# Reordered key and value projection jobs in the attention pass, moved context slots, and a batched normalise on GpSimd

A Trainium2 kernel in raw Bass, reviewed for correctness before it was run.

## The reference

~~~python
import numpy as np
import jax
import jax.numpy as jnp
def _softmax(x, axis=-1):
    return jax.nn.softmax(x, axis=axis)
def _gelu(x):
    return jax.nn.gelu(x, approximate=True)
def _silu(x):
    return jax.nn.silu(x)
def _sigmoid(x):
    return jax.nn.sigmoid(x)
def _layernorm(x, axis=-1, eps=1e-05):
    m = jnp.mean(x, axis=axis, keepdims=True)
    v = jnp.var(x, axis=axis, keepdims=True)
    return (x - m) / jnp.sqrt(v + eps)
def _scatter_add(tgt, idx, src, axis=0):
    return tgt.at[idx].add(src)
def _segment_sum(src, seg, n):
    return jax.ops.segment_sum(src, seg, n)
kernel_name = 'mk_xattn_ffn_d1_seqx_r4_2b3bef'
def setup_inputs(seed: int=0):
    np.random.seed(seed)
    _w = jnp.asarray
    def _rec_inputs():
        import jax
        import jax.numpy as jnp
        _rk = jax.random.key(seed)
        x = -0.0003929 + 0.9999 * jax.random.normal(jax.random.fold_in(_rk, 1), (8, 512, 512), jnp.float32)
        _lenS = 512 - jax.random.randint(jax.random.fold_in(_rk, 7), (8,), 0, max(1, 512 // 4) + 1, jnp.int32)
        _lenS2 = 1601 - jax.random.randint(jax.random.fold_in(_rk, 8), (8,), 0, max(1, 1601 // 4) + 1, jnp.int32)
        _ctx_2048P = jax.random.normal(jax.random.fold_in(_rk, 11), (8, 16, 512), jnp.float32)
        _ctx_2048c = jax.random.dirichlet(jax.random.fold_in(_rk, 511), 0.3 * jnp.ones((16,), jnp.float32), (8, 1601))
        _ctx_2048t = jnp.einsum('bsk,bkd->bsd', _ctx_2048c, _ctx_2048P)
        _ctx_2048t = _ctx_2048t * jax.lax.rsqrt(jnp.mean(jnp.square(_ctx_2048t)) + 1e-12) * 0.953939
        ctx_2048 = -0.000514642 + 1.00011 * (_ctx_2048t + 0.3 * jax.random.normal(jax.random.fold_in(_rk, 611), (8, 1601, 512), jnp.float32))
        return (x, ctx_2048)
    x, ctx_2048 = _rec_inputs()
    def _L0_xattn_setup():
        import jax, jax.numpy as jnp
        import numpy as np
        NUM_HEADS = 16
        def _qdq(x):
            s = jnp.maximum(jnp.max(jnp.abs(x), axis=-1, keepdims=True) / 127.0, 1e-08)
            return jnp.clip(jnp.round(x / s), -127.0, 127.0) * s
        key = jax.random.key(seed)
        ks = jax.random.split(key, 8)
        B, N, M, D = (2, 1024, 128, 512)
        w_std = 0.02
        return {'x': jax.random.normal(ks[0], (B, N, D), jnp.float32), 'cond': jax.random.normal(ks[1], (B, M, D), jnp.float32), 'wq': jax.random.normal(ks[2], (D, D), jnp.float32) * w_std, 'bq': jax.random.normal(ks[3], (D,), jnp.float32) * w_std, 'wkv': jax.random.normal(ks[4], (2 * D, D), jnp.float32) * w_std, 'bkv': jax.random.normal(ks[5], (2 * D,), jnp.float32) * w_std, 'wp': jax.random.normal(ks[6], (D, D), jnp.float32) * w_std, 'bp': jax.random.normal(ks[7], (D,), jnp.float32) * w_std}
    _L0_xattn_all = _L0_xattn_setup()
    _L0_xattn_in = {k: v for k, v in _L0_xattn_all.items() if k in ('wq', 'bq', 'wkv', 'bkv', 'wp', 'bp')}
    del _L0_xattn_all
    def _L0_ffn_setup():
        import jax, jax.numpy as jnp
        import numpy as np
        B, S, D = (4, 512, 512)
        E, K, M = (8, 2, 256)
        key = jax.random.key(seed)
        k0, k1, k2, k3, k4 = jax.random.split(key, 5)
        d_scale = D ** (-0.5)
        m_scale = M ** (-0.5)
        return {'x': jax.random.normal(k0, (B, S, D), jnp.float32), 'w_gate': jax.random.normal(k1, (D, E), jnp.float32) * d_scale, 'wi_0': jax.random.normal(k2, (E, D, M), jnp.float32) * d_scale, 'wi_1': jax.random.normal(k3, (E, D, M), jnp.float32) * d_scale, 'wo': jax.random.normal(k4, (E, M, D), jnp.float32) * m_scale}
    _L0_ffn_all = _L0_ffn_setup()
    _L0_ffn_in = {k: v for k, v in _L0_ffn_all.items() if k in ('w_gate', 'wi_0', 'wi_1', 'wo')}
    del _L0_ffn_all
    return {'x': x, 'ctx_2048': ctx_2048, 'L0_xattn_wq': _L0_xattn_in['wq'], 'L0_xattn_bq': _L0_xattn_in['bq'], 'L0_xattn_wkv': _L0_xattn_in['wkv'], 'L0_xattn_bkv': _L0_xattn_in['bkv'], 'L0_xattn_wp': _L0_xattn_in['wp'], 'L0_xattn_bp': _L0_xattn_in['bp'], 'L0_ffn_w_gate': _L0_ffn_in['w_gate'], 'L0_ffn_wi_0': _L0_ffn_in['wi_0'], 'L0_ffn_wi_1': _L0_ffn_in['wi_1'], 'L0_ffn_wo': _L0_ffn_in['wo']}
def reference(x, ctx_2048, L0_xattn_wq, L0_xattn_bq, L0_xattn_wkv, L0_xattn_bkv, L0_xattn_wp, L0_xattn_bp, L0_ffn_w_gate, L0_ffn_wi_0, L0_ffn_wi_1, L0_ffn_wo):
    import jax
    import jax.numpy as jnp
    def _L0_xattn_ref(x, cond, wq, bq, wkv, bkv, wp, bp):
        import jax, jax.numpy as jnp
        import numpy as np
        NUM_HEADS = 16
        def _qdq(x):
            s = jnp.maximum(jnp.max(jnp.abs(x), axis=-1, keepdims=True) / 127.0, 1e-08)
            return jnp.clip(jnp.round(x / s), -127.0, 127.0) * s
        B, N, C = x.shape
        M = cond.shape[1]
        H = NUM_HEADS
        Dh = C // H
        q = _qdq(x) @ _qdq(wq).T + bq
        kv = cond @ wkv.T + bkv
        k, v = jnp.split(kv, 2, axis=-1)
        q = q.reshape(B, N, H, Dh)
        k = k.reshape(B, M, H, Dh)
        v = v.reshape(B, M, H, Dh)
        scale = 1.0 / np.sqrt(Dh)
        attn = jax.nn.softmax(jnp.einsum('bnhd,bmhd->bhnm', q, k) * scale, axis=-1)
        o = jnp.einsum('bhnm,bmhd->bnhd', attn, v).reshape(B, N, C)
        out = _qdq(o) @ _qdq(wp).T + bp
        return out
    def _L0_ffn_ref(x, w_gate, wi_0, wi_1, wo):
        import jax, jax.numpy as jnp
        import numpy as np
        B, S, D = (4, 512, 512)
        E, K, M = (8, 2, 256)
        b, s, d = x.shape
        e = w_gate.shape[1]
        xf = x.reshape(-1, d)
        logits = jnp.dot(xf, w_gate)
        top_logits, top_idx = jax.lax.top_k(logits, K)
        weights = jax.nn.softmax(top_logits, axis=-1)
        flat_idx = top_idx.reshape(-1)
        sort_order = jnp.argsort(flat_idx)
        token_ids = sort_order // K
        sorted_x = jnp.take(xf, token_ids, axis=0)
        group_sizes = jnp.bincount(flat_idx, length=E).astype(jnp.int32)
        h0 = jax.lax.ragged_dot(sorted_x, wi_0, group_sizes)
        h1 = jax.lax.ragged_dot(sorted_x, wi_1, group_sizes)
        inter = jax.nn.silu(h0) * h1
        out_sorted = jax.lax.ragged_dot(inter, wo, group_sizes)
        unsort = jnp.argsort(sort_order)
        out = jnp.take(out_sorted, unsort, axis=0).reshape(-1, K, d)
        out = jnp.einsum('tkd,tk->td', out, weights)
        return out.reshape(b, s, d)
    x = x + _L0_xattn_ref(_layernorm(x, axis=-1), ctx_2048, L0_xattn_wq, L0_xattn_bq, L0_xattn_wkv, L0_xattn_bkv, L0_xattn_wp, L0_xattn_bp)
    x = x + _L0_ffn_ref(_layernorm(x, axis=-1), L0_ffn_w_gate, L0_ffn_wi_0, L0_ffn_wi_1, L0_ffn_wo)
    return x
_drawn_inputs = setup_inputs
def setup_inputs(seed=0):
    import zlib
    import numpy as np
    out = dict(_drawn_inputs(seed))
    spreads = {}
    factors = {'L0_xattn_bq': 38.053}
    for name, (base, spread) in spreads.items():
        noise = np.random.default_rng([zlib.crc32(name.encode()), seed]).standard_normal(out[name].shape)
        drawn = base * np.exp(spread * noise) if base else spread * noise
        out[name] = jnp.asarray(drawn.astype(out[name].dtype))
    for name, factor in factors.items():
        out[name] = (out[name] * factor).astype(out[name].dtype)
    return out
~~~

## The kernel before

This version passed the check below.

Parts that the change does not touch are left out, as marked.

~~~python
import itertools
from contextlib import ExitStack, contextmanager
import concourse.bass as bass
from concourse import mybir
F32 = mybir.dt.float32
F16 = mybir.dt.float16
BF16 = mybir.dt.bfloat16
I32 = mybir.dt.int32
U32 = mybir.dt.uint32
ALU = mybir.AluOpType
ACT = mybir.ActivationFunctionType
AX = mybir.AxisListType
P = 128
B, N, C = 8, 512, 512
M = 1601
H, DH = 16, 32
E, TOPK, FF = 8, 2, 256
CC = C // P
QT = N // P
HB = P // DH
NBLK = H // HB
KT = -(-M // P)
TAIL = M - (KT - 1) * P
VC = 2 * DH + 1
WSCALE = 64.0
EPS = 1e-5
ROUND = 12582912.0
QMAX = 127.0
@contextmanager
def phase(nc):
    with ExitStack() as held:
        sems = []
        def sem(name):
            sems.append(held.enter_context(nc.semaphore(name)))
# ... lines 35 to 47 left out
def sbuf(nc, held, name, shape, dt):
    return held.enter_context(nc.sbuf_tensor(name, shape, dt))
def banks(nc, held, names, dt=F32):
    n = 512 if dt == F32 else 1024
    return [held.enter_context(nc.psum_tensor(x, [P, n], dt)) for x in names]
# ... lines 53 to 131 left out
            for c in range(CC):
                sp.dma_start(raw[:, c, :], wkv_t[c * P:(c + 1) * P, :]).then_inc(loaded, 16)
        @block.vector
        def _(dve):
            dve.wait_ge(loaded, 16 * CC)
            for c in range(CC):
                dve.tensor_scalar(wkv[:, 0, c, :], raw[:, c, :], WSCALE, None, ALU.mult).then_inc(high, 1)
            for c in range(CC):
                dve.wait_ge(high, c + 1)
                dve.scalar_tensor_tensor(out=wkv[:, 1, c, :], in0=raw[:, c, :], scalar=WSCALE,
                                         in1=wkv[:, 0, c, :], op0=ALU.mult, op1=ALU.subtract)
def inverse_std(dve, done, var, std, rstd, tmp):
    done(dve.reciprocal(rstd, std))
    done(dve.tensor_tensor(tmp, rstd, rstd, ALU.mult))
    done(dve.scalar_tensor_tensor(out=tmp, in0=var, scalar=EPS, in1=tmp, op0=ALU.add, op1=ALU.mult))
    done(dve.tensor_scalar(tmp, tmp, -0.5, 1.5, ALU.mult, ALU.add))
    done(dve.tensor_tensor(rstd, rstd, tmp, ALU.mult))
ROUNDS = 4
TERMS = 3
GROUP = 2
GROUPS = -(-KT // GROUP)
SLOTS = HB * GROUPS
UNITS = B * NBLK
LAST = UNITS * SLOTS
LAG = 3
NP = 4
KEY_CUTS = [0, 512, 896, 1280, M]
RANGE_TILES = [range(KEY_CUTS[r] // P, -(-KEY_CUTS[r + 1] // P)) for r in range(4)]
STACK_CUTS = [0, KEY_CUTS[3], M]
LATE_GROUP = KEY_CUTS[3] // (GROUP * P)
NRAW = 4
BANKS = 3
SUM_LOW, SUM_HIGH = 0.5, float(2 ** 20)
OUT_HIGH = 1e30
TT = B * N // P
TILES = 72
assert TILES * P >= B * N * TOPK + E * (P - 1)
def group_tiles(g):
    return range(GROUP * g, min(GROUP * g + GROUP, KT))
def rows_of(kt):
    return P if kt < KT - 1 else TAIL
def steps_of(job):
    kind, _, r = job
    width = KEY_CUTS[r + 1] - KEY_CUTS[r] if kind == "k" else P
    return [width] * (TERMS * CC * (1 if kind == "k" else len(RANGE_TILES[r])))
OUT_SLOTS = dict(load=-6, bias=-2, round=0, ints=3, turn=6, stats=22)
OUT_SLOTS_END = dict(load=0, bias=4, round=0, ints=1, turn=2, stats=8)
NORM_SLOTS = dict(centre=0, high=1, low=2, xn_turn=7, xn_store=6)
NORM_SLOTS_END = dict(centre=0, high=1, low=2, xn_turn=3, xn_store=3)
QUANT_SLOTS = dict(q_round=0, q_ints=3, q_turn=6)
QUANT_SLOTS_FIRST = dict(q_round=0, q_ints=1, q_turn=2)
FOLLOWS = {
    "gate": dict(logits=1), "project": dict(y=1, x2=2, x2_store=8), "turn": dict(turned=1, project=4),
    "xn_turn": dict(xn_copy=1, gate=4), "q_turn": dict(q_turned=1), "q_project": dict(q_u=1, q_high=4, q_low=5, q_store=8),
}
FOLLOWS_END = {
    "gate": dict(logits=1), "project": dict(y=1, x2=2, x2_store=3), "turn": dict(turned=1, project=2),
    "xn_turn": dict(xn_copy=1, gate=2), "q_turn": dict(q_turned=1), "q_project": dict(q_u=1, q_high=2, q_low=3, q_store=5),
}
FIRST, END = -48, LAST + 48
class Plan:
    def __init__(self):
        self.table = {}
        for b in range(B):
            at = (NBLK * (b - 1)) * SLOTS if b else FIRST
            main = b > 0
            self.put("q_load", b, 0, at)
            self.put("q_aggregate", b, 0, at + (14 if main else 12))
            self.put("q_norm", b, 0, at + (15 if main else 12))
            self.put("q_scales", b, 0, at + (34 if main else 18))
            self.put("sx_store", b, 0, at + (36 if main else 18))
            self.put("sx_load", b, 0, at + (43 if main else 19))
            for m in range(QT):
                self.put("q_stats", b, m, at + (6 + 2 * m if main else 8 + m))
                self.put("q_centre", b, m, at + (24 + 2 * m if main else 13 + m))
                self.put("q_amax", b, m, at + (27 + 2 * m if main else 14 + m))
                for name, d in (QUANT_SLOTS if main else QUANT_SLOTS_FIRST).items():
                    self.put(name, b, m, at + d + (36 + 12 * m if main else 19 + 2 * m))
            for kb in range(NBLK):
                self.put("q_project", b, kb, at + (82 + 4 * kb if main else 30 + 2 * kb))
            at = NBLK * (b + 1) * SLOTS
            main = b + 1 < B
            self.put("scales", b, 0, at + (26 if main else 10))
            self.put("aggregate", b, 0, at + (88 if main else 29))
            self.put("norm", b, 0, at + (88 if main else 29))
            for m in range(QT):
                self.put("amax", b, m, at + (18 + 2 * m if main else 6 + m))
                for name, d in (OUT_SLOTS if main else OUT_SLOTS_END).items():
                    self.put(name, b, m, at + d + (28 + 12 * m if main else 11 + 3 * m))
                for name, d in (NORM_SLOTS if main else NORM_SLOTS_END).items():
                    self.put(name, b, m, at + d + (100 + 8 * m if main else 30 + 3 * m))
            for r in range(4):
                for c in range(CC):
                    at = (NBLK * b - 2) * SLOTS + 12 + 7 * r + (0, 2, 3, 5)[c] if b else FIRST + 6 + 2 * (CC * r + c)
                    self.put("context", b, CC * r + c, at)
                    self.put("context_load", b, CC * r + c, at - 6 if b else FIRST)
        slices = {}
        self.end = {}
        for u in range(UNITS):
            new = [(kind, u, r) for r in range(4) for kind in "kv"]
            if u == 0:
                for job in new:
                    at = FIRST + 18 + 6 * job[2] + (2 if job[0] == "v" else 0)
                    slices.setdefault(at, []).extend((job, m) for m in range(len(steps_of(job))))
                    self.end[job] = at
                continue
            at = (u - 1) * SLOTS
            load = [len(group_tiles(s % GROUPS)) for s in range(SLOTS)]
            total = sum(sum(steps_of(job)) for job in new)
            slot_end = [sum(load[:s + 1]) * total / sum(load) for s in range(SLOTS)]
            spent = 0
            for job in new:
                for m, step in enumerate(steps_of(job)):
                    spent += step
                    s = at + min(sum(e < spent - 0.5 for e in slot_end), SLOTS - 1)
                    slices.setdefault(s, []).append((job, m))
                self.end[job] = s
        for job, s in self.end.items():
            self.put(job[0] + "_ends", job[1], job[2], s + 1)
            if job[0] == "k" and job[2] >= 2:
                self.put("stack", job[1], job[2] - 2, s + 3)
        for v in range(UNITS):
            self.put("normalise", v, 0, (v + 1) * SLOTS + (16 if v % NBLK == 2 else 5))
            self.put("queries", v, 0, (v - 1) * SLOTS + 16 if v else -4)
        self.work, self.bank, self.turn, self.finish = {}, {}, {}, {}
        free_from, count = [FIRST] * BANKS, [0] * BANKS
        waiting, alone_until = [], FIRST
        def start(job, until):
            n = min(range(BANKS), key=lambda n: free_from[n])
            self.bank[job], self.turn[job] = n, count[n]
            count[n] += 1
            free_from[n] = until
        for s in range(FIRST, END):
            inside = 0 <= s < LAST
            for job, m in slices.get(s, []):
# ... lines 267 to 270 left out
                if m == len(steps_of(job)) - 1:
                    self.finish[job] = len(self.finish) + 1
            for kind in FOLLOWS:
                waiting += [(kind, b, m) for b, m in self.at(kind, s)]
            while waiting and min(free_from) <= s and (not inside or alone_until <= s):
                job = waiting.pop(0)
# ... lines 277 to 283 left out
    def put(self, name, b, m, s):
        assert FIRST <= s < END, (name, b, m, s)
        self.table.setdefault((name, s), []).append((b, m))
    def at(self, name, s):
        return self.table.get((name, s), [])
def attention_pass(nc, k, t):
    plan = Plan()
    with phase(nc) as (block, sem):
        scores, shifted, lows, used = (sem("a_" + x) for x in ("scores", "exp", "lows", "used"))
        projected, highs = sem("a_projected"), sem("a_highs")
        free = [sem(f"a_free{n}") for n in range(BANKS)]
        keys_in = [[sem(f"a_keys_in{h}{n}") for n in range(2)] for h in range(2)]
# ... lines 296 to 328 left out
        def _(sp):
            def load_queries(v):
                sp.wait_ge(q_out[v % 2], 32 * (v // 2 + 1))
                if v >= 2:
                    sp.wait_ge(scores, SLOTS * (v - 1))
                b, kb = v // NBLK, v % NBLK
                for s in range(TERMS):
                    sp.dma_start(t["q_stack"][v % 2][s * DH:(s + 1) * DH, :, :],
                                 t["q_t"][1 if s == 2 else 0, kb, :, b * N:(b + 1) * N]
                                 .rearrange("(j d) n -> d j n", d=DH)).then_inc(queries_in[v % 2], 16)
            def stack_keys(u, h):
                wait_freed(sp, ("k", u, 2 + h))
                a, e = STACK_CUTS[h], STACK_CUTS[h + 1]
                for j in range(HB):
                    for s in range(TERMS):
                        sp.dma_start(t["k_stack"][u % 2][s * DH:(s + 1) * DH, j, a:e],
                                     t["k_parts"][j * DH:(j + 1) * DH, s % 2, a:e]).then_inc(keys_in[h][u % 2], 16)
            def load_context(b, n):
                p = b * 4 * CC + n
# ... lines 348 to 351 left out
                sp.dma_start(t["ctx_raw"][p % NRAW][:, 0:e - a],
                             t["ctx_t"][b, c * P:(c + 1) * P, a:e]).then_inc(ctx_in[p % NRAW], 16)
            for s in range(FIRST, END):
                for b, _ in plan.at("q_load", s):
                    if b >= 1:
                        for n in range(2):
                            sp.wait_ge(q_out[n], 32 * (NBLK // 2) * b)
                    sp.dma_start(t["xm"][:, :, :],
                                 t["x"][b * N:(b + 1) * N, :].rearrange("(t p) c -> p t c", p=P)).then_inc(q_in, 16)
# ... lines 361 to 371 left out
                for b, _ in plan.at("sx_load", s):
                    sp.wait_ge(sx_out, 16 * (b + 1))
                    if b >= 1:
                        wait_freed(sp, ("q_project", b - 1, NBLK - 1))
                    sp.dma_start(t["sx_row"][:, :],
                                 t["sx"][b * N:(b + 1) * N][None, :].to_broadcast([P, N])).then_inc(sx_in, 16)
                for b, kb in plan.at("q_store", s):
                    i = b * NBLK + kb
                    sp.wait_ge(q_low, i + 1)
                    sp.dma_start(t["q_t"][:, kb, :, b * N:(b + 1) * N].rearrange("s p n -> p s n"),
# ... lines 382 to 399 left out
        def _(pe):
            def do_scores(s):
                v, j, g = s // SLOTS, s % SLOTS // GROUPS, s % GROUPS
                if s >= 2:
                    pe.wait_ge(shifted, s - 1)
                if s % SLOTS == 0:
                    pe.wait_ge(keys_in[0][v % 2], 16 * TERMS * HB * (v // 2 + 1))
                    pe.wait_ge(queries_in[v % 2], 16 * TERMS * (v // 2 + 1))
                if s % SLOTS == LATE_GROUP:
                    pe.wait_ge(keys_in[1][v % 2], 16 * TERMS * HB * (v // 2 + 1))
                for n, kt in enumerate(group_tiles(g)):
                    r = rows_of(kt)
                    mm = pe.matmul(t["ps_s"][s % 2][0:r, n * N:(n + 1) * N],
                                   t["k_stack"][v % 2][0:TERMS * DH, j, kt * P:kt * P + r],
                                   t["q_stack"][v % 2][0:TERMS * DH, j, :], start=True, stop=True)
                mm.then_inc(scores, 1)
            def begin(job):
                if plan.turn[job] >= 1:
                    pe.wait_ge(freed(job), plan.turn[job])
            def project_keys(job, m):
                _, u, r = job
                c, term = m // TERMS, m % TERMS
                w_part, x_part = (0, 0, 1)[term], (0, 1, 0)[term]
                c0, a, e = u % NBLK * P, KEY_CUTS[r], KEY_CUTS[r + 1]
                if m == 0:
                    begin(job)
                    pe.wait_ge(ctx_split, CC * (4 * (u // NBLK) + r + 1))
                mm = pe.matmul(bank(job)[:, 0:e - a], t["wkv"][:, w_part, c, c0:c0 + P], t["ctx"][:, x_part, c, a:e],
                               start=(m == 0), stop=(m == TERMS * CC - 1))
                if m == TERMS * CC - 1:
                    mm.then_inc(projected, 1)
            def project_values(job, m):
                _, u, r = job
                n, m = m // (TERMS * CC), m % (TERMS * CC)
                kt = RANGE_TILES[r][n]
                c0 = C + u % NBLK * P
                c, term = m // TERMS, m % TERMS
                w_part, x_part = (0, 0, 1)[term], (0, 1, 0)[term]
# ... lines 438 to 498 left out
            def do_values(s):
                v, j, g = s // SLOTS, s % SLOTS // GROUPS, s % GROUPS
                head = s // GROUPS
                pe.wait_ge(lows, s + 1)
# ... lines 503 to 505 left out
                for n, kt in enumerate(group_tiles(g)):
                    r = rows_of(kt)
                    if j == 0 and kt * P in KEY_CUTS:
                        wait_freed(pe, ("v", v, KEY_CUTS.index(kt * P)))
                    val = t["v"][v % 2][0:r, kt, j, :]
                    for low, part in enumerate((p_high, t["p_low"][s % NP])):
# ... lines 512 to 516 left out
                mm.then_inc(used, 1)
            for s in range(FIRST, END):
                if 0 <= s < LAST:
                    do_scores(s)
# ... lines 521 to 540 left out
        def _(act):
            def exponentials(s):
# ... lines 543 to 548 left out
                act.activation(t["p"][s % NP][0:r, 0:len(tiles) * N], t["ps_s"][s % 2][0:r, 0:len(tiles) * N],
                               ACT.Exp, scale=float(DH) ** -0.5 / WSCALE).then_inc(shifted, 1)
            def keys_high(u, r):
                a, e = KEY_CUTS[r], KEY_CUTS[r + 1]
                wait_matmuls(act, ("k", u, r))
                if u >= 1 and r == 0:
                    act.wait_ge(keys_in[0][(u - 1) % 2], 16 * TERMS * HB * ((u - 1) // 2 + 1))
                if u >= 1 and r == 3:
                    act.wait_ge(keys_in[1][(u - 1) % 2], 16 * TERMS * HB * ((u - 1) // 2 + 1))
                act.activation(t["k_parts"][:, 0, a:e], bank(("k", u, r))[:, 0:e - a], ACT.Identity,
                               bias=t["bk"][:, u % NBLK:u % NBLK + 1]).then_inc(highs, 1)
            def values_high(u, r):
                tiles = RANGE_TILES[r]
                wait_matmuls(act, ("v", u, r))
                if u >= 2 and r == 0:
                    act.wait_ge(used, SLOTS * (u - 1))
                act.copy(t["v"][u % 2][:, tiles[0]:tiles[-1] + 1, :, :].rearrange("p t h c -> p (t h) c")[:, :, 0:DH],
                         bank(("v", u, r))[:, 0:len(tiles) * P].rearrange("p (t d) -> p t d", d=DH)).then_inc(highs, 1)
            def copy_out(head):
                v, j = head // HB, head % HB
                act.wait_ge(used, GROUPS * (head + 1))
                if j == 0 and v >= 2:
# ... lines 571 to 573 left out
            def context_high(b, n):
# ... lines 575 to 578 left out
                if b >= 1 and c == 0:
                    wait_matmuls(act, ("v", NBLK * b - 1, r))
                act.copy(t["ctx"][:, 0, c, a:e], t["ctx_raw"][p % NRAW][:, 0:e - a]).then_inc(ctx_high, 1)
            for s in range(FIRST, END):
                if s > LAG and (s - LAG) % GROUPS == 0 and s <= LAST + LAG:
                    copy_out((s - LAG) // GROUPS - 1)
# ... lines 585 to 603 left out
                for b, m in plan.at("q_turned", s):
                    job = ("q_turn", b, m)
                    wait_matmuls(act, job)
                    if b >= 1 and m == 0:
                        wait_matmuls(act, ("q_project", b - 1, NBLK - 1))
                    act.copy(t["xq_t"][:, :, m * P:(m + 1) * P],
                             bank(job)[:, :].bitcast(BF16)[:, 0:C].rearrange("p (c n) -> p c n", c=CC)).then_inc(freed(job), 1)
                for b, kb in plan.at("q_high", s):
                    i = b * NBLK + kb
                    wait_freed(act, ("q_project", b, kb))
                    if i >= 2:
# ... lines 615 to 637 left out
                for b, m in plan.at("high", s):
                    i = b * QT + m
                    act.wait_ge(centred, i + 1)
                    if i >= 2:
                        act.wait_ge(xn_out[i % 2], 16 * (i // 2))
                        wait_matmuls(act, ("xn_turn", (i - 2) // QT, (i - 2) % QT))
                    act.activation(t["xn_parts"][i % 2][:, 0, :], t["o_full"][b % 2][:, m, :], ACT.Identity,
                                   scale=t["rstd"][:, m:m + 1]).then_inc(xn_high, 1)
                for b, m in plan.at("xn_copy", s):
                    i = b * QT + m
                    job = ("xn_turn", b, m)
                    wait_matmuls(act, job)
                    if i >= 2:
                        wait_matmuls(act, ("gate", (i - 2) // QT, (i - 2) % QT))
                    act.copy(t["xn_t"][i % 2][:, :, :, :].rearrange("p s c n -> p (s c n)"),
                             bank(job)[:, :].bitcast(F16)).then_inc(freed(job), 1)
        @block.vector
        def _(dve):
            done = Steps(dve, dve_step)
            def low_probabilities(s):
                g = s % GROUPS
                tiles = group_tiles(g)
                r, n = rows_of(tiles[-1]), len(tiles) * N
                dve.wait_ge(shifted, s + 1)
                full = t["p"][s % NP][0:r, 0:n]
                high = full.bitcast(BF16).rearrange("p (n two) -> p n two", two=2)[:, :, 1]
                dve.tensor_tensor(t["p_low"][s % NP][0:r, 0:n], full, high, ALU.subtract).then_inc(lows, 1)
            def keys_low(u, r):
                job = ("k", u, r)
                a, e = KEY_CUTS[r], KEY_CUTS[r + 1]
                dve.wait_ge(highs, 8 * u + 2 * r + 1)
                dve.scalar_tensor_tensor(out=t["k_parts"][:, 1, a:e], in0=bank(job)[:, 0:e - a],
                                         scalar=t["bk"][:, u % NBLK:u % NBLK + 1], in1=t["k_parts"][:, 0, a:e],
                                         op0=ALU.add, op1=ALU.subtract).then_inc(freed(job), 1)
            def values_low(u, r):
                job = ("v", u, r)
                tiles = RANGE_TILES[r]
                v = t["v"][u % 2][:, tiles[0]:tiles[-1] + 1, :, :].rearrange("p t h c -> p (t h) c")
                dve.wait_ge(highs, 8 * u + 2 * r + 2)
                dve.tensor_tensor(v[:, :, DH:2 * DH],
                                  bank(job)[:, 0:len(tiles) * P].rearrange("p (t d) -> p t d", d=DH),
                                  v[:, :, 0:DH], ALU.subtract).then_inc(freed(job), 1)
            def invert(v):
                dve.wait_ge(out_copied, HB * (v + 1))
                dve.reciprocal(t["o_inv"][:, v, :, :], t["o_sums"][v % 2][:, :, :, 2 * DH]).then_inc(inverted, 1)
            def guess_inverse(var, v, rstd):
                done(dve.tensor_scalar(v, var, EPS, None, ALU.add))
                return dve.tensor_scalar(rstd.bitcast(I32), v.bitcast(I32), -0.5, float(0x5F3759DF), ALU.mult, ALU.add)
            dve.memset(t["ctx"][:, :, :, M:KT * P], 0.0).then_inc(padded, 1)
            dve.memset(t["unround"][:, :], -ROUND)
            for n in range(2):
                last = dve.memset(t["v"][n][:, :, :, 2 * DH], WSCALE)
            done(last)
            for s in range(FIRST, END):
                if 0 <= s < LAST:
                    low_probabilities(s)
                for u, r in plan.at("k_ends", s):
                    keys_low(u, r)
                for u, r in plan.at("v_ends", s):
                    values_low(u, r)
                if s > LAG + 2 and (s - LAG - 2) % SLOTS == 0 and s <= LAST + LAG + 2:
                    invert((s - LAG - 2) // SLOTS - 1)
                for b, n in plan.at("context", s):
                    if b == 0:
                        context_low(dve, b, n)
                for b, m in plan.at("q_stats", s):
                    dve.wait_ge(q_in, 16 * (b + 1))
                    done(dve.bn_stats(t["st"][:, m, :], t["xm"][:, m, :]))
                for b, _ in plan.at("q_aggregate", s):
# ... lines 707 to 738 left out
                for b, kb in plan.at("q_low", s):
                    i = b * NBLK + kb
                    dve.wait_ge(q_high, i + 1)
                    dve.scalar_tensor_tensor(out=t["q_parts"][i % 2][:, 1, :], in0=t["xm"][:, kb, :],
                                             scalar=t["bq"][:, kb:kb + 1], in1=t["q_parts"][i % 2][:, 0, :],
                                             op0=ALU.add, op1=ALU.subtract).then_inc(q_low, 1)
                for b, m in plan.at("amax", s):
                    dve.wait_ge(out_ready, NBLK * (b + 1))
                    done(dve.tensor_reduce(t["o_amax"][:, m:m + 1], t["o_full"][b % 2][:, m, :], AX.X, ALU.max,
                                           apply_absolute_value=True))
# ... lines 749 to 764 left out
                    mv = t["moments"][:, b * QT:(b + 1) * QT, :]
                    for m in range(QT):
                        last = dve.bn_aggr(mv[:, m, :], t["st"][:, QT + m, :])
                    done(last)
                    if b >= 1:
                        dve.wait_ge(xn_high, b * QT)
                    guess_inverse(mv[:, :, 1], t["var"][:, :], t["rstd"][:, :]).then_inc(measured, 1)
                for b, m in plan.at("low", s):
                    i = b * QT + m
                    dve.wait_ge(rooted, b + 1)
                    dve.wait_ge(xn_high, i + 1)
                    dve.scalar_tensor_tensor(out=t["xn_parts"][i % 2][:, 1, :], in0=t["o_full"][b % 2][:, m, :],
                                             scalar=t["rstd"][:, m:m + 1], in1=t["xn_parts"][i % 2][:, 0, :],
                                             op0=ALU.mult, op1=ALU.subtract).then_inc(xn_low, 1)
                for b, m in plan.at("logits", s):
                    job = ("gate", b, m)
                    wait_matmuls(dve, job)
                    dve.tensor_reduce(t["logits"][:, b * QT + m, :],
                                      bank(job)[:, 0:2 * E].rearrange("p (two e) -> p e two", two=2), AX.X,
                                      ALU.add).then_inc(freed(job), 1)
        @block.gpsimd
        def _(pool):
            out_done = Steps(pool, out_step)
            def normalise(v):
                b, kb = v // NBLK, v % NBLK
                sums, out = t["o_sums"][v % 2], t["o_full"][b % 2][:, :, kb * P:(kb + 1) * P]
                heads = out.rearrange("p q (j d) -> p j q d", d=DH)
                pool.wait_ge(out_copied, HB * (v + 1))
                if kb == 0 and b >= 2:
                    pool.wait_ge(xn_low, QT * (b - 1))
                for j in range(HB):
                    last = pool.tensor_tensor(heads[:, j], sums[:, j, :, 0:DH], sums[:, j, :, DH:2 * DH], ALU.add)
                out_done(last)
                pool.wait_ge(inverted, v + 1)
                for j in range(HB):
                    last = pool.tensor_tensor(heads[:, j], heads[:, j],
                                              t["o_inv"][:, v, j, :, None].to_broadcast([P, QT, DH]), ALU.mult)
                out_done(last)
                pool.tensor_tensor(out, out, t["bv_row"][:, None, kb * P:(kb + 1) * P].to_broadcast([P, QT, P]),
                                   ALU.add).then_inc(out_ready, 1)
            def inverse_std(v, rstd):
                r = t["rstd_tmp"][:, :]
                for n in range(3):
                    out_done(pool.tensor_tensor(r, rstd, rstd, ALU.mult))
                    out_done(pool.tensor_tensor(r, r, v, ALU.mult))
                    out_done(pool.tensor_scalar(r, r, -0.5, 1.5, ALU.mult, ALU.add))
                    last = pool.tensor_tensor(rstd, rstd, r, ALU.mult)
                    if n < 2:
                        out_done(last)
                return last
            for s in range(FIRST, END):
                for b, n in plan.at("context", s):
                    if b >= 1:
                        context_low(pool, b, n)
                for b, _ in plan.at("q_norm", s):
                    pool.wait_ge(q_measured, b + 1)
                    if b >= 1:
                        pool.wait_ge(q_centred, b * QT)
                        pool.wait_ge(q_scaled, 2 * b)
                    out_done(pool.tensor_scalar(t["q_nmean"][:, :], t["q_mv"][:, :, 0], -1.0, None, ALU.mult))
                    inverse_std(t["q_var"][:, :], t["q_rstd"][:, :]).then_inc(q_rooted, 1)
                for b, _ in plan.at("norm", s):
                    mv = t["moments"][:, b * QT:(b + 1) * QT, :]
                    pool.wait_ge(measured, b + 1)
                    if b >= 1:
                        pool.wait_ge(xn_low, b * QT)
                    out_done(pool.tensor_scalar(t["nmean"][:, :], mv[:, :, 0], -1.0, None, ALU.mult))
                    inverse_std(t["var"][:, :], t["rstd"][:, :]).then_inc(rooted, 1)
                for v, _ in plan.at("normalise", s):
# ... lines 834 to 845 left out
def attention(nc, k, t):
    with ExitStack() as held:
# ... lines 848 to 850 left out
        t["ctx_raw"] = [sb(f"ctx_raw{n}", [P, 512]) for n in range(NRAW)]
        t["v"] = [sb(f"v{n}", [P, KT, HB, VC], F16) for n in range(2)]
        t["k_stack"] = [sb(f"k_stack{n}", [TERMS * DH, HB, M], F16) for n in range(2)]
        t["k_parts"] = sb("k_parts", [P, 2, M], F16)
        t["p"] = [sb(f"p{n}", [P, GROUP * N]) for n in range(NP)]
        t["p_low"] = [sb(f"p_low{n}", [P, GROUP * N], F16) for n in range(NP)]
        t["q_stack"] = [sb(f"q_stack{n}", [TERMS * DH, HB, N], F16) for n in range(2)]
        t["o_sums"] = [sb(f"o_sums{n}", [P, HB, QT, VC]) for n in range(2)]
        t["o_full"] = [sb(f"o_full{n}", [P, QT, C]) for n in range(2)]
        t["oq"], t["oq_t"] = sb("oq", [P, C], BF16), sb("oq_t", [P, CC, P], BF16)
# ... lines 861 to 870 left out
        t["ps_s"] = [held.enter_context(nc.psum_tensor(f"ps_s{n}", [P, GROUP * N], F32)) for n in range(2)]
# ... lines 872 to 874 left out
def judge_range(nc, k, t):
    with ExitStack() as held, phase(nc) as (block, sem):
        sb = lambda name, shape: sbuf(nc, held, "j_" + name, shape, F32)
        fine, finite = sb("fine", [P, UNITS * HB * QT]), sb("finite", [P, TT])
        worst, fit = sb("worst", [P, 2]), sb("fit", [P, 1])
        ps = banks(nc, held, ["j_ps"])[0]
        step, ready, summed = sem("j_step"), sem("j_ready"), sem("j_summed")
        @block.vector
        def _(dve):
            done = Steps(dve, step)
            inv = t["o_inv"][:, :, :, :].rearrange("p u j q -> p (u j q)")
            means = t["moments"][:, :, 0]
            dve.tensor_scalar(fine[:, :], inv, 1.0 / (SUM_HIGH * WSCALE), None, ALU.is_ge)
# ... lines 888 to 901 left out
def attention_with_maximum(nc, k, t):
    ROUNDS = [range(0, 8), range(8, KT)]
    with ExitStack() as held:
# ... lines 905 to 917 left out
        ps_s = held.enter_context(nc.psum_tensor("g_ps_s", [P, 2048], F32))
        ps_t = held.enter_context(nc.psum_tensor("g_ps_t", [P, 1024], F32))
        ps_p, ps_o = banks(nc, held, ["g_ps_p", "g_ps_o"])
        with nc.Fori(0, B) as b, nc.Fori(0, NBLK) as kb, phase(nc) as (block, sem):
# ... lines 922 to 926 left out
            STEPS = [(j, n) for j in range(HB) for n in range(QT)]
            scale = float(DH) ** -0.5
            @block.sync
            def _(sp):
# ... lines 931 to 933 left out
                with nc.allow_non_contiguous_dma(reason="one bias for each partition"):
                    sp.dma_start(bk[:, :], t["bkv"][bass.ds(kb * P, P)].rearrange("(p a) -> p a", a=1)).then_inc(loaded, 16)
                sp.dma_start(bv[:, :], t["bkv"][bass.ds(kb * P + C, P)][None, :].to_broadcast([P, P])).then_inc(loaded, 16)
                with nc.allow_non_contiguous_dma(reason="one bias for each partition"):
                    sp.dma_start(bq[:, :], t["bq_in"][bass.ds(kb * P, P)].rearrange("(p a) -> p a", a=1)).then_inc(loaded, 16)
# ... lines 939 to 943 left out
            def _(pe):
# ... lines 945 to 960 left out
                for i, (j, n) in enumerate(STEPS):
                    if i > 0:
                        pe.wait_ge(raised, i)
                    for a in range(0, M, 512):
                        e = min(a + 512, M)
                        last = pe.matmul(ps_s[:, a:e], q_t[j * DH:(j + 1) * DH, n * P:(n + 1) * P],
                                         k_t[j * DH:(j + 1) * DH, a:e], start=True, stop=True)
                    last.then_inc(scored, 1)
                    pe.wait_ge(raised, i + 1)
# ... lines 970 to 979 left out
                    for kt in range(KT):
                        r = rows_of(kt)
                        last = pe.matmul(ps_o[:, 0:DH], prob_t[0:r, kt, :], v[0:r, kt, j * DH:(j + 1) * DH],
                                         start=(kt == 0), stop=(kt == KT - 1))
                    last.then_inc(weighed, 1)
# ... lines 985 to 1031 left out
def project_outputs(nc, k, t):
    with ExitStack() as held:
# ... lines 1034 to 1048 left out
        with nc.Fori(0, B // ROUNDS) as i, phase(nc) as (block, sem):
# ... lines 1050 to 1079 left out
            def _(pool):
                def add_bias(n):
                    pool.wait_ge(x_in[n % 2], 16 * (n // 2 + 1))
                    pool.tensor_tensor(xin[n % 2][:, :, :], xin[n % 2][:, :, :],
                                       t["bp_row"][:, None, :].to_broadcast([P, QT, C]), ALU.add).then_inc(biased, 1)
                add_bias(0)
                for n in range(ROUNDS):
# ... lines 1087 to 1224 left out
PIECES = 3
MB = FF // P
def route(nc, k, t):
    with ExitStack() as held, phase(nc) as (block, sem):
# ... lines 1229 to 1296 left out
        def _(act):
# ... lines 1298 to 1303 left out
            act.copy(lane[:, :, :], lane_i[:, :, :].to_broadcast([P, P, TT]))
            act.copy(number[:, :, :], number_i[:, :, :].to_broadcast([P, TILES, TT])).then_inc(spread, 1)
            act.wait_ge(gap_ready, 1)
            act.activation(ratio[:, :], gap[:, :], ACT.Exp, scale=1.0 / WSCALE).then_inc(ratio_ready, 1)
# ... lines 1308 to 1435 left out
NX = 4
NY = 4
# ... lines 1438 to 1573 left out
def combine(nc, t):
    with ExitStack() as held, phase(nc) as (block, sem):
        NB = 4
# ... lines 1577 to 1609 left out
def program(nc, x, ctx_t, wq, bq, wkv_t, bkv, wp, bp, w_gate, wi_0, wi_1, w_out, out):
# ... lines 1611 to 1622 left out
    ):
        t[name] = nc.dram_tensor("d_" + name, shape, dt).ap()
    with ExitStack() as held:
# ... lines 1626 to 1632 left out
        with ExitStack() as outputs:
# ... lines 1634 to 1637 left out
            with ExitStack() as early:
# ... lines 1639 to 1642 left out
                with ExitStack() as first, phase(nc) as (block, sem):
# ... lines 1644 to 1646 left out
                    def _(sp):
                        sp.dma_start(t["bp_row"][:, :], bp[None, :].to_broadcast([P, C])).then_inc(rows_in, 16)
                        sp.dma_start(t["bv_row"][:, :], bkv[C:2 * C][None, :].to_broadcast([P, C])).then_inc(rows_in, 16)
                        sp.dma_start(gate_raw[:, :, :], w_gate.rearrange("(c p) e -> p c e", p=P)).then_inc(rows_in, 16)
                        with nc.allow_non_contiguous_dma(reason="one bias for each partition"):
# ... lines 1652 to 1678 left out
        t["res_in"] = held.enter_context(nc.semaphore("res_in"))
        run_experts(nc, k, t)
        combine(nc, t)
def kernel(**inputs):
# ... lines 1683 to 1692 left out
    for name, axes in order:
        a = _np.ascontiguousarray(_np.transpose(_np.asarray(inputs[name]), axes))
        arrays[f"in_{name}_dram"] = a
        args.append(nc.dram_tensor(f"in_{name}_dram", a.shape, _mybir.dt.from_np(a.dtype), kind="ExternalInput").ap())
    args.append(nc.dram_tensor("out_0_dram", (B, N, C), F32, kind="ExternalOutput").ap())
# ... lines 1698 to 1701 left out
~~~

## The change

The projections of the next unit are issued as k0, k1, v0, k2, v1, k3, v2, v3 instead of strict key/value pairs, so that the key stacks are ready several slots before the scores need them. `JOB_ORDER` drives both the plan and the counts that the Vector engine waits for on `highs`, and the context conversions move two slots later to follow the later value jobs. On GpSimd, the per-head loops in `normalise` become one add and one multiply over all four heads.

~~~diff
--- before.py
+++ after.py
@@ -158,8 +158,9 @@
 KEY_CUTS = [0, 512, 896, 1280, M]
 RANGE_TILES = [range(KEY_CUTS[r] // P, -(-KEY_CUTS[r + 1] // P)) for r in range(4)]
 STACK_CUTS = [0, KEY_CUTS[3], M]
 LATE_GROUP = KEY_CUTS[3] // (GROUP * P)
+JOB_ORDER = [("k", 0), ("k", 1), ("v", 0), ("k", 2), ("v", 1), ("k", 3), ("v", 2), ("v", 3)]
 NRAW = 4
 BANKS = 3
 SUM_LOW, SUM_HIGH = 0.5, float(2 ** 20)
 OUT_HIGH = 1e30
@@ -221,18 +222,18 @@
                 for name, d in (NORM_SLOTS if main else NORM_SLOTS_END).items():
                     self.put(name, b, m, at + d + (100 + 8 * m if main else 30 + 3 * m))
             for r in range(4):
                 for c in range(CC):
-                    at = (NBLK * b - 2) * SLOTS + 12 + 7 * r + (0, 2, 3, 5)[c] if b else FIRST + 6 + 2 * (CC * r + c)
+                    at = (NBLK * b - 2) * SLOTS + 14 + 7 * r + (0, 2, 3, 5)[c] if b else FIRST + 6 + 2 * (CC * r + c)
                     self.put("context", b, CC * r + c, at)
                     self.put("context_load", b, CC * r + c, at - 6 if b else FIRST)
         slices = {}
         self.end = {}
         for u in range(UNITS):
-            new = [(kind, u, r) for r in range(4) for kind in "kv"]
+            new = [(kind, u, r) for kind, r in JOB_ORDER]
             if u == 0:
                 for job in new:
-                    at = FIRST + 18 + 6 * job[2] + (2 if job[0] == "v" else 0)
+                    at = FIRST + 18 + (0, 6, 8, 12, 14, 18, 20, 22)[new.index(job)]
                     slices.setdefault(at, []).extend((job, m) for m in range(len(steps_of(job))))
                     self.end[job] = at
                 continue
             at = (u - 1) * SLOTS
@@ -664,17 +665,17 @@
                 dve.tensor_tensor(t["p_low"][s % NP][0:r, 0:n], full, high, ALU.subtract).then_inc(lows, 1)
             def keys_low(u, r):
                 job = ("k", u, r)
                 a, e = KEY_CUTS[r], KEY_CUTS[r + 1]
-                dve.wait_ge(highs, 8 * u + 2 * r + 1)
+                dve.wait_ge(highs, 8 * u + JOB_ORDER.index(("k", r)) + 1)
                 dve.scalar_tensor_tensor(out=t["k_parts"][:, 1, a:e], in0=bank(job)[:, 0:e - a],
                                          scalar=t["bk"][:, u % NBLK:u % NBLK + 1], in1=t["k_parts"][:, 0, a:e],
                                          op0=ALU.add, op1=ALU.subtract).then_inc(freed(job), 1)
             def values_low(u, r):
                 job = ("v", u, r)
                 tiles = RANGE_TILES[r]
                 v = t["v"][u % 2][:, tiles[0]:tiles[-1] + 1, :, :].rearrange("p t h c -> p (t h) c")
-                dve.wait_ge(highs, 8 * u + 2 * r + 2)
+                dve.wait_ge(highs, 8 * u + JOB_ORDER.index(("v", r)) + 1)
                 dve.tensor_tensor(v[:, :, DH:2 * DH],
                                   bank(job)[:, 0:len(tiles) * P].rearrange("p (t d) -> p t d", d=DH),
                                   v[:, :, 0:DH], ALU.subtract).then_inc(freed(job), 1)
             def invert(v):
@@ -791,16 +792,12 @@
                 heads = out.rearrange("p q (j d) -> p j q d", d=DH)
                 pool.wait_ge(out_copied, HB * (v + 1))
                 if kb == 0 and b >= 2:
                     pool.wait_ge(xn_low, QT * (b - 1))
-                for j in range(HB):
-                    last = pool.tensor_tensor(heads[:, j], sums[:, j, :, 0:DH], sums[:, j, :, DH:2 * DH], ALU.add)
-                out_done(last)
+                out_done(pool.tensor_tensor(heads, sums[:, :, :, 0:DH], sums[:, :, :, DH:2 * DH], ALU.add))
                 pool.wait_ge(inverted, v + 1)
-                for j in range(HB):
-                    last = pool.tensor_tensor(heads[:, j], heads[:, j],
-                                              t["o_inv"][:, v, j, :, None].to_broadcast([P, QT, DH]), ALU.mult)
-                out_done(last)
+                out_done(pool.tensor_tensor(heads, heads, t["o_inv"][:, v, :, :, None].to_broadcast([P, HB, QT, DH]),
+                                            ALU.mult))
                 pool.tensor_tensor(out, out, t["bv_row"][:, None, kb * P:(kb + 1) * P].to_broadcast([P, QT, P]),
                                    ALU.add).then_inc(out_ready, 1)
             def inverse_std(v, rstd):
                 r = t["rstd_tmp"][:, :]
~~~

## The check

The check is the build for the chip, then a run in the instruction-level simulator with its race detector on. The run must end, and the outputs must be finite and agree with the reference within bounds. The ways it can end:

A. it passes
B. a data race: two accesses to the same memory (SBUF, PSUM or DRAM) that nothing orders, a PSUM bank conflict among them
C. a semaphore race: a wait that different increments can meet, or an increment or clear that is not ordered with a wait and can change what the wait sees
D. deadlock or hang: instructions wait on each other for ever, whether the build finds the cycle, the simulator stops, or the run times out
E. NaN or inf turns up in an output or on the way
F. wrong values: finite, but they differ from the reference by more than the check allows
G. a read of memory that was never written or still holds another tile's data, or an access out of bounds
H. the build refuses the kernel: no space, an operand or instruction that the hardware rules do not allow, or a check of the builder such as low-precision accumulation
I. the chip stops the program with an error

## The review, before the run

**Job slots.** Summing `steps_of` gives 6144 for k0 and v0, 3852 for k3 and 4608 for the other five, 39180 in all. The 52 tile loads of a unit carry 753.5 each. The jobs then end at relative slots k0 4, k1 7, v0 11, k2 15, v1 18, k3 21, v2 24, v3 27. No two ends share a slot. For unit 0 the ends are FIRST+18, 24, 26, 30, 32, 36, 38, 40, also distinct and in `JOB_ORDER`.

**`highs`.** ACT increments it once per job, at the `k_ends` or `v_ends` slot. With distinct slots the eight increments of a unit arrive in `JOB_ORDER`, so `8 * u + JOB_ORDER.index(...) + 1` names the right one. The old `2 * r + 1` and `2 * r + 2` are replaced in both users shown. Safe.

**`k_parts` (one buffer).** Key jobs still run r = 0, 1, 2, 3. `keys_high` waits for the previous unit's first stack at r = 0, which covers r = 1 and 2, and for the second stack at r = 3. `stack_keys` waits for k2 or k3 to be freed. The Vector engine reaches that point after k0 and k1. Safe.

**`k_stack`.** The stacks are issued at relative slots 18 and 24. The last scores of unit u-2 precede the k2 and k3 matmuls in PE order, and the freed wait carries that ordering to SP. Safe.

**`v`.** v0 is still the first value job, so its `act.wait_ge(used, SLOTS * (u - 1))` protects the later ranges. v3 still ends in slot 27, is freed in slot 28 and is first read by PE at slot 36 (kt = 10, lag 3). Safe.

**`ctx`.** Before overwriting range r, `context_high` waits for `("v", NBLK * b - 1, r)`. Every v_r still follows k_r, so that wait covers the key reads too. It also means that k_r's `ctx_split` wait serves v_r. Value jobs end at 11, 18, 24, 27, and context conversion begins at 14, 21, 28, 35 and ends at 19, 26, 33, 40. The next unit's key jobs begin at 28, 32, 39, 46. Each conversion therefore lies after its last reader and before its first consumer, with no cycle. `context_load` stays six slots ahead, one slot after its raw buffer's earlier conversion. Safe.

**PSUM banks.** A bank whose release comes after PE's claim in program order would hang: the Vector engine starts each slot with `low_probabilities(s)`, which needs that slot's scores. Every job lasts at least three slots, so two projections overlap only at a boundary, leaving a third bank for the other work. Unit 0's starts, merged with `q_turn` at 21–27 and `q_project` at 30–36, also fit three banks. The planner lines that set `until` and `alone_until` are not shown, so this place deserves the least trust.

**Delayed work.** SP waits on its own stores: `q_store` for kb 0 falls at 90 plus delay, and `queries` at 100. The next `q_load` is at 112, against 102 plus delay. Work items are nominally about four slots apart, so a ten-slot delay is implausible.

**Normalise.** All operands are [P, 4, 4, 32]. Output steps are 32, 512, 1; sums steps are 260, 65, 1; `o_inv` steps are 4, 1, 0. That is three free dimensions beyond the partition. The Trainium skill's SBUF page says partitions come from dim 0 alone and later dims are element steps. Its DVE scalar-operand page describes a layout of three 3-D patterns, which these operands fit. The in-place multiply reads and writes identical addresses. `out_done` is still called twice, and `inverted` is awaited before `o_inv` is read. Each add and multiply is the same as before, so rounding is unchanged.

**Uninitialised reads.** The padded context columns and the `WSCALE` column of `v` keep their memsets.

A 89%, B 2%, C 1%, D 4%, E 0.5%, F 1%, G 0.5%, H 1.5%, I 0.5%.

Forecast: A

## The result

The version passed the check. It also gave the right result on a Trainium2 chip.

## An earlier try

An earlier version of this change deadlocked:

~~~text
DeadlockException: Deadlock detected!
simulate(): machine quiescent with 32 timeline(s) still parked — deadlock:
  core 0 I-2107: parked on DeviceAcquire { device: Engine { engine: PE, component: WAIT_STAGE }, role: OTHER, parts: DeviceParts { mask: 65535, mode: 0 } }
  core 0 I-2107: parked on SemWait { wait: SyncWait { sync_type: semaphore, id: 138, ant_name: Some("a_ctx_split"), wait_mode: sem_ge_imm, wait_value: Some(16), wait_reg: None }, receive_overhead_ns: 29 }
  core 0 I-2108: parked on DeviceAcquire { device: Engine { engine: PE, component: WAIT_STAGE }, role: OTHER, parts: DeviceParts { mask: 65535, mode: 0 } }
  core 0 I-2109: parked on DeviceAcquire { device: Engine { engine: PE, component: WAIT_STAGE }, role: OTHER, parts: DeviceParts { mask: 65535, mode: 0 } }
  core 0 I-2110: parked on DeviceAcquire { device: Engine { engine: PE, component: WAIT_STAGE }, role: OTHER, parts: DeviceParts { mask: 65535, mode: 0 } }
  core 0 I-2111: parked on DeviceAcquire { device: Engine { engine: PE, component: WAIT_STAGE }, role: OTHER, parts: DeviceParts { mask: 65535, mode: 0 } }
[cut]
~~~

From that version to this one:

~~~diff
--- before.py
+++ after.py
@@ -226,19 +226,19 @@
                     at = (NBLK * b - 2) * SLOTS + 14 + 7 * r + (0, 2, 3, 5)[c] if b else FIRST + 6 + 2 * (CC * r + c)
                     self.put("context", b, CC * r + c, at)
                     self.put("context_load", b, CC * r + c, at - 6 if b else FIRST)
         slices = {}
         self.end = {}
         for u in range(UNITS):
             new = [(kind, u, r) for kind, r in JOB_ORDER]
             if u == 0:
                 for job in new:
-                    at = FIRST + 18 + (0, 4, 6, 10, 12, 16, 18, 20)[new.index(job)]
+                    at = FIRST + 18 + (0, 6, 8, 12, 14, 18, 20, 22)[new.index(job)]
                     slices.setdefault(at, []).extend((job, m) for m in range(len(steps_of(job))))
                     self.end[job] = at
                 continue
             at = (u - 1) * SLOTS
             load = [len(group_tiles(s % GROUPS)) for s in range(SLOTS)]
             total = sum(sum(steps_of(job)) for job in new)
             slot_end = [sum(load[:s + 1]) * total / sum(load) for s in range(SLOTS)]
             spent = 0
             for job in new:
~~~

## Which parts matter

Each of these was run through the same check:

- the change without its part at lines 668 to 668 (from `dve.wait_ge(highs, 8 * u + 2 * r + 1)`) of the kernel before: deadlocked ("DeadlockException: Deadlock detected! / simulate(): machine quiescent with 12 timeline(s) still parked — deadlock: /   core 0 I-2037: parked on SemWait { wait: SyncWait { sync_type: semaphore, id: 124, ant_name: Some("a_free0"), wait_mode: sem_ge_imm, wait_value: Some(2), wait_reg: None }, receive_overhead_ns: 12 }")
- the change without its part at lines 676 to 676 (from `dve.wait_ge(highs, 8 * u + 2 * r + 2)`) of the kernel before: failed with a data race ("PsumBankConflict: PSUM bank conflict (core 0): DVE READ(ps_p2) and the earlier PE WRITE(ps_p2) both use PSUM bank 7, partitions 0-31, and nothing orders them: the earlier instruction is PE instruction #108 and engine DVE is only synchronized with PE instructions through #72. Two engines may not access one 2048-byte PSUM bank within the same 32-partition quadrant at the same time, reads included and whether or not their bytes overlap (here partitions 0-127 on PE and 0-127 on DVE): the bank is one single-ported RAM per partition and the hardware does not a")

## Why

**`highs` counts.** ACT adds one to `highs` per finished job, and the Vector engine picks its job by count. In `JOB_ORDER` the counts within a unit are k0 1, k1 2, v0 3, k2 4, v1 5, k3 6, v2 7, v3 8. `8 * u + JOB_ORDER.index(("k", r)) + 1` and its value twin give exactly these numbers. They hold because no two jobs of a unit end in one slot: 4, 7, 11, 15, 18, 21, 24, 27 in later units, and FIRST+18, 24, 26, 30, 32, 36, 38, 40 in unit 0.

Both left-out runs confirm that each line is needed.

- **Old value counts** (2, 4, 6, 8). These are one too low for v0, v1 and v2, so the Vector engine goes ahead on the preceding key job's increment. `highs` is what orders `values_low` behind PE, through ACT's `wait_matmuls`. The run reported `DVE READ(ps_p2)` against `PE WRITE(ps_p2)`, with DVE "only synchronized with PE instructions through #72" while the write was #108.
- **Old key counts** (1, 3, 5, 7). These are one too high for k1, k2 and k3. `keys_low` stands in the slot after its key job. It waits there for ACT's copy of a value job that PE finishes in a later slot, and its own `.then_inc(freed(job), 1)` comes after that wait. Where ACT, ahead of that copy, needs work that stands behind this wait on the Vector engine, such as a `q_round` that `q_ints` waits for, this closes a cycle. The run deadlocked with `a_free0` parked at 2, which is a bank release. The message names neither the engine nor the job, so which of the three jammed is not settled.

**Unit 0 against the context conversion.** For b = 0 the context pieces sit at `FIRST + 6 + 2 * (CC * r + c)`, so the last piece of range 3 is at FIRST+36. `project_keys` waits for `CC * (4 * (u // NBLK) + r + 1)`, which is 16 for r = 3. The first instruction in PE order to need 16 is k3 of unit 0.

In the earlier try k3 was at FIRST+18+16 = FIRST+34, so its `k_ends` was at FIRST+35. In code order the Vector engine reaches `keys_low(0, 3)` at FIRST+35 and the last `context_low` at FIRST+36. PE waited for `ctx_split` 16. By the code the Vector engine would then be waiting for `highs` 6, which needs ACT's copy of k3 and so k3's matmuls on PE. The conversion that would have released PE stood one slot behind. The tool showed PE parked on `a_ctx_split` at 16.

The present offset 18 puts k3 at FIRST+36 and its `k_ends` at FIRST+37, after the conversion. By this count 17 would still fail, because the Vector engine handles `k_ends` before `context` within a slot (not run). The new table gives all four key jobs the slots they had before the change: 18, 24, 30 and 36.

**Later batches.** The conversions start at 14, 21, 28 and 35, while the last readers end at 11, 18, 24 and 27. `wait_matmuls(act, ("v", NBLK * b - 1, r))` enforces this order, and it covers the key reads because k_r precedes v_r in `JOB_ORDER`. Whether the old 12 would also have passed was not run.

**`normalise`.** The single add and single multiply cover the same elements as the two loops over four heads. `out_done` is still called after each, and `pool.wait_ge(inverted, v + 1)` still precedes the read of `o_inv`. The check and the chip run both accepted the larger access patterns.

The bank planner's hidden lines are backed here by the passing run, not by reading. Its margin cannot be read off the page.

## On a chip

The result states that this version also gave the right result on a Trainium2 chip, so the pass is backed there; how many runs or input draws is not shown. One matter to keep in view is the Trainium skill's GPSIMD Engine Reference: consecutive Pool instructions do not synchronise the eight cores, so a read of partitions that another core wrote needs a wait. In the code `normalise` reads and writes the same partitions throughout, so each core touches only its own partitions.

## The review in hindsight

The forecast was right. The deciding step was the slot table: it computed every job's end, found them distinct, and concluded that "the eight increments of a unit arrive in `JOB_ORDER`". The two left-out runs show that those counts carry the change.

There is one real gap. The `ctx` paragraph compares only the later batches' conversions, at 14, 21, 28 and 35, with their readers and consumers. It never sets unit 0's key jobs against `FIRST + 6 + 2 * (CC * r + c)`, although the review's own list places k3 at FIRST+36. That formula gives FIRST+36 for the last piece, so the margin is zero, and the earlier try deadlocked exactly there. The paragraph's "with no cycle" was therefore shown for the later batches only.

The least trust went to the planner's `until` and `alone_until`. The start-up table, fully visible in the diff, deserved it at least as much.

## What to carry to other kernels

When jobs that share one counting semaphore are reordered, recompute every consumer's count. In the runs above a count one too high deadlocked, and a count one too low left the Vector engine's read of a PSUM bank unordered against a PE write to it. When a job moves to an earlier slot, find the slot of its last input and the slot where each engine first waits on the job. An engine that must both make the input and wait for the result has to reach the input first, and the start-up table needs this check separately from the steady state.
